# A change to a kernel

A Trainium2 kernel in Tile for eight cores. Each change is traced through the code before it is run; then its result is given, and at the end why.

## The inputs

From the reference program:

~~~python
kernel_name = 'mk_prb_d1_jaxref_r8_5b882e'
~~~

The reference program's inputs, by name, type and shape, before any split over the cores:

~~~text
L0_attn_x: bfloat16 [16, 256, 128]
L0_attn_Wq: bfloat16 [128, 128]
L0_attn_bq: bfloat16 [128]
L0_attn_Wk: bfloat16 [128, 128]
L0_attn_bk: bfloat16 [128]
L0_attn_Wv: bfloat16 [128, 128]
L0_attn_bv: bfloat16 [128]
L0_attn_Wo: bfloat16 [128, 128]
L0_attn_bo: bfloat16 [128]
L0_attn_phase_modulators: bfloat16 [16, 16]
L0_attn_interference_weights: bfloat16 [16]
L0_ffn_gate_w: bfloat16 [8, 128]
L0_ffn_w1: bfloat16 [8, 128, 512]
L0_ffn_b1: bfloat16 [8, 512]
L0_ffn_w2: bfloat16 [8, 512, 128]
L0_ffn_b2: bfloat16 [8, 128]
~~~

## The kernel

This version passes the check below. Parts that the changes do not touch are left out, as marked.

~~~python
import numpy as np
import concourse.bass as bass
import concourse.tile as tile
from concourse import mybir
from concourse.masks import make_identity
DT = mybir.dt
ALU = mybir.AluOpType
ACT = mybir.ActivationFunctionType
AX = mybir.AxisListType
BF, F32, I32, I16 = DT.bfloat16, DT.float32, DT.int32, DT.int16
ALL = ("core_a", "core_b", "hbm")
NB, SEQ, EMB = 16, 256, 128
NT = NB * SEQ // 128
WL, HD, HPC = 16, 8, 2
NE, DFF, CAP = 8, 512, 640
CB = 8
CT = CB * 2
PIECES = ((0, 0, 2), (0, 2, 8), (1, 0, 8), (0, 8, 16), (1, 8, 14), (1, 14, 16))
SENDS = {3: (0, 8), 4: (8, 14), 5: (14, 16)}
# ... lines 20 to 30 stand in the diff
        self.eng, self.cost, self.t = eng, cost, 0.0
    def __getattr__(self, name):
        call = getattr(self.eng, name)
        def issue(**kw):
            self.t += self.cost(name, kw)
            return call(**kw)
        return issue
def _fast(ap):
    return ap is None or (ap.dtype in (BF, I16) and "PSUM" not in str(ap.space))
def vector_cost(name, kw):
# ... lines 41 to 43 left out
    if name == "reciprocal":
        return 65.0 + 6.25 * n
    ptr = 60.0 if any(not isinstance(kw.get(z), (int, float, type(None))) for z in ("scalar1", "scalar2", "scalar")) else 0.0
    if name == "tensor_copy":
        return 65.0 + (0.53 if kw["in_"].dtype in (BF, I16) else 1.04) * n
# ... lines 49 to 69 left out
def kernel(tc, ins, outs):
    nc = tc.nc
    ins = {k: v[tuple(slice(None) for _ in v.shape)] for k, v in ins.items()}
    V, G = Paced(nc.vector, vector_cost), Paced(nc.gpsimd, pool_cost)
    S, PE = nc.scalar, nc.tensor
    x = ins["L0_attn_x"]
    out = outs[0][:, :, :]
    groups = [list(range(8))]
# ... lines 78 to 88 left out
    ):
        xs = cp.tile([128, NT, EMB], BF, name="xs")
        xv = x.rearrange("b (t p) e -> p (b t) e", p=128)
        wqk = cp.tile([128, 128], BF, name="wqk")
        bqk = cp.tile([128, 1], BF, name="bqk")
        wv = cp.tile([128, HPC * HD], BF, name="wv")
# ... lines 95 to 97 left out
        xo = cp.tile([128, 4, EMB], BF, name="xo")
        gw = cp.tile([NE, EMB], BF, name="gw")
        b1r = cp.tile([32, 128], BF, name="b1r")
        b2r = cp.tile([NE, EMB], BF, name="b2r")
        bvc = cp.tile([128, 1], BF, name="bvc")
        bor = cp.tile([1, EMB], BF, name="bor")
        wo = cp.tile([128, EMB], BF, name="wo")
        w1s = cp.tile([128, NE, DFF], BF, name="w1s")
        w2s = cp.tile([128, NE, 4, EMB], BF, name="w2s")
        ident = cp.tile([128, 128], BF, name="ident")
        v9 = cp.tile([128, NT, HPC, HD + 1], BF, name="v9")
# ... lines 109 to 121 left out
        iw16 = cp.tile([128, WL], F32, name="iw16")
        def rest_of_loads():
            for a, b in ((4, 10), (10, 16), (16, 24), (24, 32)):
                nc.sync.dma_start(out=xs[:, a:b, :], in_=xv[:, a:b, :])
            nc.sync.dma_start(out=gw[:], in_=ins["L0_ffn_gate_w"])
            nc.sync.dma_start(out=b1r[:], in_=ins["L0_ffn_b1"].rearrange("e (j f) -> (e j) f", f=128))
            nc.sync.dma_start(out=b2r[:], in_=ins["L0_ffn_b2"])
            nc.sync.dma_start(out=bvc[:], in_=ins["L0_attn_bv"].unsqueeze(1))
            nc.sync.dma_start(out=bor[:], in_=ins["L0_attn_bo"].unsqueeze(0))
            nc.sync.dma_start(out=wo[:], in_=ins["L0_attn_Wo"])
            nc.sync.dma_start(out=w1s[:], in_=ins["L0_ffn_w1"].rearrange("e d f -> d e f"))
            for e in range(NE):
                nc.sync.dma_start(out=w2s[:, e], in_=ins["L0_ffn_w2"][e].rearrange("(j p) d -> p j d", p=128))
        def constants():
            nc.sync.dma_start(out=xs[:, 0:4, :], in_=xv[:, 0:4, :])
            nc.scalar.dma_start(out=pm[:], in_=ins["L0_attn_phase_modulators"].unsqueeze(0).broadcast_to([128, WL, HPC]))
            for j, nm in enumerate(("L0_attn_Wq", "L0_attn_Wk")):
                nc.sync.dma_start(out=wst[:, j], in_=ins[nm])
            nc.vector.memset(warm[:], 0.0)
            S.activation(out=warm[:], in_=warm[:], func=ACT.Sin)
            nc.vector.memset(bqk[:], 0.0)
            for j, nm in enumerate(("L0_attn_bq", "L0_attn_bk")):
                for h in range(HPC):
                    nc.sync.dma_start(out=bqk[64 * j + 32 * h : 64 * j + 32 * h + HD, :],
                                      in_=ins[nm][h * HD : (h + 1) * HD].unsqueeze(1))
            nc.sync.dma_start(out=wv[:], in_=ins["L0_attn_Wv"])
            nc.sync.dma_start(out=iwb[:], in_=ins["L0_attn_interference_weights"].unsqueeze(0).broadcast_to([128, WL]))
            nc.gpsimd.memset(wqk[:], 0.0)
            make_identity(nc, ident[:])
            G.tensor_copy(out=pmf[:].rearrange("p (h w) -> p w h", h=HPC), in_=pm[:])
            G.tensor_scalar(out=ki[:], in0=pmf[:], scalar1=float(1 / np.pi), scalar2=None, op0=ALU.mult)
            G.tensor_copy(out=kf[:], in_=ki[:])
            for c in (3.140625, float(np.pi - 3.140625)):
                G.tensor_scalar(out=k2[:], in0=kf[:], scalar1=c, scalar2=None, op0=ALU.mult)
                G.tensor_tensor(out=pmf[:], in0=pmf[:], in1=k2[:], op=ALU.subtract)
            S.activation(out=sn[:], in_=pmf[:], func=ACT.Sin)
            S.activation(out=warm[:], in_=warm[:], func=ACT.Exp)
            for j in range(2):
                G.tensor_copy(out=wqk[:, 64 * j : 64 * j + 64].rearrange("p (h c) -> p h c", h=2)[:, :, 0:HD],
                              in_=wst[:, j].rearrange("p (h d) -> p h d", h=HPC))
            G.tensor_tensor(out=sn[:], in0=sn[:], in1=sn[:], op=ALU.mult)
            G.tensor_scalar(out=scl[:], in0=sn[:], scalar1=-SCALE, scalar2=SCALE, op0=ALU.mult, op1=ALU.add)
            G.tensor_scalar(out=scb[:], in0=scl[:], scalar1=float(128.0 / np.log(2.0)), scalar2=None, op0=ALU.mult)
            nc.gpsimd.memset(v9[:], 1.0)
            nc.gpsimd.memset(hsel[:], 0.0)
            for h in range(HPC):
                nc.gpsimd.memset(hsel[32 * h : 32 * h + 32, h : h + 1], 1.0)
            G.tensor_scalar(out=iw16[:], in0=iwb[:], scalar1=1.0 / WL, scalar2=None, op0=ALU.mult)
        def ln_stats(src, n, tag):
# ... lines 171 to 176 stand in the diff
            V.tensor_tensor(out=df[:], in0=st[:, :, 1], in1=st[:, :, 4], op=ALU.subtract)
            vs = wp.tile([128, n], F32, name="vs" + tag)
            V.tensor_tensor(out=vs[:], in0=st[:, :, 2], in1=st[:, :, 5], op=ALU.add)
            V.tensor_tensor(out=df[:], in0=df[:], in1=df[:], op=ALU.mult)
            V.scalar_tensor_tensor(out=vs[:], in0=df[:], scalar=32.0, in1=vs[:], op0=ALU.mult, op1=ALU.add)
            V.tensor_scalar(out=vs[:], in0=vs[:], scalar1=1.0 / 128, scalar2=1e-5, op0=ALU.mult, op1=ALU.add)
            yi = wp.tile([128, n], I32, name="yi" + tag)
            V.tensor_scalar(out=yi[:], in0=vs[:].bitcast(I32), scalar1=1, scalar2=None, op0=ALU.arith_shift_right)
            V.tensor_scalar(out=yi[:], in0=yi[:], scalar1=-1.0, scalar2=float(0x5F3759DF), op0=ALU.mult, op1=ALU.add)
            rs = wp.tile([128, n], F32, name="rs" + tag)
            y = yi[:].bitcast(F32)
            for it in range(3):
                t = wp.tile([128, n], F32, name="nt" + tag)
                V.scalar_tensor_tensor(out=t[:], in0=y, scalar=-0.5, in1=y, op0=ALU.mult, op1=ALU.mult)
                V.tensor_tensor(out=t[:], in0=t[:], in1=vs[:], op=ALU.mult)
                V.scalar_tensor_tensor(out=rs[:], in0=t[:], scalar=1.5, in1=y, op0=ALU.add, op1=ALU.mult)
# ... lines 193 to 247 stand in the diff
            sq = wp.tile([64, 2, 512], BF, name="ge")
            V.tensor_tensor(out=sq[:, 0], in0=qT[:, cols], in1=qT[:, cols], op=ALU.mult)
            V.tensor_tensor(out=sq[:, 1], in0=kT[:, cols], in1=kT[:, cols], op=ALU.mult)
            pn = ps_m.tile([128, 4, 2, HPC], F32, name="mm")
            for t in range(4):
                for j in range(2):
                    PE.matmul(pn[:, t, j], lhsT=sq[:, j, 128 * t : 128 * t + 128], rhs=hsel[:], start=True, stop=True)
            yield
            V.tensor_copy(out=nrm[:, g : g + 4], in_=pn[:])
        def check_range():
            nb16 = cp.tile([128, NT * 2 * HPC], BF, name="nb16")
            V.tensor_scalar(out=nb16[:], in0=nrm[:].rearrange("p t j h -> p (t j h)"), scalar1=1.01, scalar2=None, op0=ALU.mult)
            pn = ps_m.tile([128, 128], BF, name="mm")
            PE.transpose(pn[:], nb16[:], ident[:])
            nmx = cp.tile([128, 1], BF, name="nmx")
            V.tensor_reduce(out=nmx[:], in_=pn[:], axis=AX.X, op=ALU.max)
            pr1 = ps_m.tile([1, 128], BF, name="mm")
            PE.transpose(pr1[:], nmx[:], ident[:])
            bm = cp.tile([1, NB, 2, HPC], F32, name="bm")
            pv4 = pr1[:].rearrange("p (b t j) -> p b t j", b=NB, t=2)
            row = cp.tile([1, NB, 2, 2 * HPC], F32, name="nrow")
            V.tensor_copy(out=row[:], in_=pv4)
            V.tensor_tensor(out=bm[:].rearrange("p b j h -> p b (j h)"), in0=row[:, :, 0], in1=row[:, :, 1], op=ALU.max)
            bp = cp.tile([1, NB, HPC], F32, name="bp")
            V.tensor_tensor(out=bp[:], in0=bm[:, :, 0], in1=bm[:, :, 1], op=ALU.mult)
            ok = cp.tile([1, NB, HPC], F32, name="okr")
            V.tensor_scalar(out=ok[:], in0=bp[:], scalar1=(SMAX / SCALE) ** 2, scalar2=None, op0=ALU.is_le)
            okm = cp.tile([1, 1], F32, name="okm")
# ... lines 276 to 299 stand in the diff
            onesb = cp.tile([128, 128], BF, name="onesb")
            nc.gpsimd.memset(onesb[:], 1.0)
            tri = cp.tile([128, 128], BF, name="tri")
            nc.gpsimd.memset(tri[:], 1.0)
            nc.gpsimd.affine_select(out=tri[:], in_=tri[:], compare_op=ALU.is_ge, fill=0.0, base=0,
                            pattern=[[1, 128]], channel_multiplier=-1)
            lt = cp.tile([128, 8, 8], F32, name="lt")
            nc.gpsimd.memset(lt[:], 1.0)
            nc.gpsimd.affine_select(out=lt[:], in_=lt[:], compare_op=ALU.is_gt, fill=0.0, base=0,
                            pattern=[[1, 8], [-1, 8]], channel_multiplier=0)
            sel = cp.tile([128, 8], F32, name="sel")
            G.tensor_copy(out=sel[:].unsqueeze(1), in_=lt[:, bass.ds(pid, 1), :])
            ewt = cp.tile([128, NE], F32, name="ewt")
# ... lines 313 to 319 stand in the diff
                                scalar2=nm[:, t : t + 1], op0=ALU.mult, op1=ALU.add)
            yield
            for g in range(0, NT, 8):
                two = norms(g), norms(g + 4)
                for z in two:
                    next(z)
                yield
                for z in two:
                    next(z, None)
            yield
            check_range()
            yield
            pg = ps_m.tile([128, 512], BF, name="mm")
            PE.transpose(pg[:, 0:NE], gw[:], ident[0:NE, 0:NE])
            PE.transpose(pg[:, 128:160], b1r[:], ident[0:32, 0:32])
            gT = cp.tile([128, NE], BF, name="gT")
            V.tensor_copy(out=gT[:], in_=pg[:, 0:NE])
            b1s = cp.tile([128, 32], F32, name="b1s")
            V.tensor_copy(out=b1s[:], in_=pg[:, 128:160])
            pt = ps_m.tile([128, 512], BF, name="mm")
            for t in range(4):
                PE.transpose(pt[:, 128 * t : 128 * t + 128], xo[:, t, :], ident[:])
            xoT = cp.tile([128, 512], BF, name="xoT")
            V.tensor_copy(out=xoT[:], in_=pt[:])
            pt2 = ps_m.tile([128, 512], BF, name="mm")
            for t in range(4):
                PE.transpose(pt2[:, 128 * t : 128 * t + 128], xno[:, t, :], ident[:])
            xnoT = cp.tile([128, 512], BF, name="xnoT")
            V.tensor_copy(out=xnoT[:], in_=pt2[:])
            yield
            pl = ps_m.tile([128, 5, NE], F32, name="mm")
            for t in range(4):
                PE.matmul(pl[:, t], lhsT=xoT[:, 128 * t : 128 * t + 128], rhs=gT[:], start=True, stop=True)
            PE.matmul(pl[:, 4], lhsT=onesb[:], rhs=gT[:], start=True, stop=True)
            gs = cp.tile([128, NE], F32, name="gs")
            V.tensor_scalar(out=gs[:], in0=pl[:, 4], scalar1=-0.5, scalar2=None, op0=ALU.mult)
            lgt = cp.tile([128, 4, NE], F32, name="lgt")
            for t in range(4):
                V.scalar_tensor_tensor(out=lgt[:, t], in0=gs[:], scalar=sm[:, t : t + 1], in1=pl[:, t], op0=ALU.mult, op1=ALU.add)
            V.tensor_tensor(out=lgt[:], in0=lgt[:], in1=rs[:].unsqueeze(2).broadcast_to([128, 4, NE]), op=ALU.mult)
            mx = cp.tile([128, 4], F32, name="mx")
            V.tensor_reduce(out=mx[:], in_=lgt[:], axis=AX.X, op=ALU.max)
            V.tensor_tensor(out=lgt[:], in0=lgt[:], in1=mx[:].unsqueeze(2).broadcast_to([128, 4, NE]), op=ALU.subtract)
            mk = cp.tile([128, 4, NE], F32, name="mk")
            V.scalar_tensor_tensor(out=mk[:], in0=lgt[:], scalar=0.0, in1=ewt[:].unsqueeze(1).broadcast_to([128, 4, NE]),
                                   op0=ALU.is_equal, op1=ALU.mult)
            fm = cp.tile([128, 4], F32, name="fm")
            V.tensor_reduce(out=fm[:], in_=mk[:], axis=AX.X, op=ALU.max)
            mkb = cp.tile([128, 4, NE], BF, name="mkb")
            V.tensor_tensor(out=mkb[:], in0=mk[:], in1=fm[:].unsqueeze(2).broadcast_to([128, 4, NE]), op=ALU.is_equal)
            for _ in range(2):
                yield
            ex = cp.tile([128, 4, NE], F32, name="ex")
            S.activation(out=ex[:], in_=lgt[:], func=ACT.Exp)
            zz = cp.tile([128, 4], F32, name="zz")
            V.tensor_reduce(out=zz[:], in_=ex[:], axis=AX.X, op=ALU.add)
            pr = cp.tile([128, 4], F32, name="pr")
            V.reciprocal(out=pr[:], in_=zz[:])
            yield
            pc = ps_m.tile([128, 5, NE], F32, name="mm")
            for t in range(4):
                PE.matmul(pc[:, 4], lhsT=onesb[:], rhs=mkb[:, t], start=(t == 0), stop=(t == 3))
            for t in range(4):
                for t2 in range(t + 1):
                    PE.matmul(pc[:, t], lhsT=(tri if t2 == t else onesb)[:], rhs=mkb[:, t2], start=(t2 == 0), stop=(t2 == t))
            V.tensor_copy(out=cnt[:, 0:NE], in_=pc[:, 4])
            rk = cp.tile([128, 4, NE], F32, name="rk")
            V.tensor_copy(out=rk[:], in_=pc[:, 0:4])
            cnt_all = cp.tile([128, 8, NE + 1], F32, name="cnt_all")
            with tc.collective(replica_groups=groups, shared_outs=[cnt_all[:]], sems=1) as cc:
                inc = cc.remote_dma_broadcast_einops(cnt_all[:], cnt[:], remote_sem=cc.sems[0], repeat="R p f -> S p R f")
                cc.wait_inc(cc.sems[0], inc, acquire=[cnt_all[:]])
            yield
            off = cp.tile([128, 8, NE], F32, name="off")
            for _ in range(3):
                yield
            V.tensor_reduce(out=flag[:], in_=cnt_all[0:1, :, NE], axis=AX.X, op=ALU.max)
            V.tensor_tensor(out=off[:], in0=cnt_all[:, :, 0:NE], in1=sel[:].unsqueeze(2).broadcast_to([128, 8, NE]), op=ALU.mult)
            offs = cp.tile([128, NE], F32, name="offs")
            V.tensor_reduce(out=offs[:], in_=off[:].rearrange("p r e -> p e r"), axis=AX.X, op=ALU.add)
            V.tensor_tensor(out=rk[:], in0=rk[:], in1=offs[:].unsqueeze(1).broadcast_to([128, 4, NE]), op=ALU.add)
            gate = cp.tile([128, 4, NE], F32, name="gate")
            V.scalar_tensor_tensor(out=gate[:], in0=rk[:], scalar=CAP + 0.5, in1=mkb[:], op0=ALU.is_lt, op1=ALU.mult)
            V.tensor_tensor(out=gate[:], in0=gate[:], in1=pr[:].unsqueeze(2).broadcast_to([128, 4, NE]), op=ALU.mult)
            bvr = cp.tile([128, 128], BF, name="bvr")
            V.tensor_scalar(out=bvr[:], in0=onesb[:], scalar1=bvc[:], scalar2=None, op0=ALU.mult)
            pb = ps_m.tile([128, 2, EMB], F32, name="mm")
            PE.matmul(pb[:, 0], lhsT=bvr[:], rhs=wo[:], start=True, stop=True)
            PE.matmul(pb[:, 1], lhsT=onesb[0:1, :], rhs=bor[:], start=True, stop=True)
            crow = cp.tile([128, EMB], F32, name="crow")
            V.tensor_scalar(out=crow[:], in0=pb[:, 0], scalar1=siw[:], scalar2=None, op0=ALU.mult)
            V.tensor_tensor(out=crow[:], in0=crow[:], in1=pb[:, 1], op=ALU.add)
            acc = cp.tile([128, 4, EMB], F32, name="macc")
            G.tensor_tensor(out=acc[:], in0=xo[:], in1=crow[:].unsqueeze(1).broadcast_to([128, 4, EMB]), op=ALU.add)
# ... lines 414 to 439 stand in the diff
            yield
        comb = cp.tile([128, NT, HPC, HD], BF, name="comb")
        ov = out.rearrange("b (t p) e -> p (b t) e", p=128)
        bav = base_all[:].rearrange("p r t e -> p (r t) e")
        def finish(b0, b1):
# ... lines 445 to 482 stand in the diff
        making = [0] * len(PIECES)
        held = 0
        cur, act = 0, 0.0
        def choose():
            t = max(V.t, G.t, act)
            for i in range(max(cur, 1), min(cur + 2, len(PIECES))):
                h, b0, b1 = PIECES[i]
                nw = CB // (b1 - b0)
                if not all((h, b) in traced for b in range(b0, b1)) or hi[i] - lo[i] < (4 if nw > 1 else 2) * nw:
                    continue
                need = 3.0 * nw * (b1 - b0) * 2 * SEQ + MARGIN
                if i > cur or t + need < act + (hi[i] - lo[i] - 1 - nw) * unit[i]:
                    return i, nw
            return None
        def offload():
            nonlocal held
            todo = []
            def start():
                nonlocal held
                if not todo:
                    pick = choose() if held < 2 else None
                    if pick is None:
                        return None
                    i, nw = pick
                    h, b0, b1 = PIECES[i]
                    nb = b1 - b0
                    hi[i] -= nw
                    making[i] += 1
                    held += 1
                    E = eo.tile([128, CB, 2, SEQ], BF, name="Eo")
                    ws = list(range(hi[i], hi[i] + nw))
                    item = [i, ws, E, nw * nb]
                    if nw == 1:
                        parts = [[(c, ws[0], c, nb // 2)] for c in (0, nb // 2)]
# ... lines 517 to 523 stand in the diff
                    col = h * WL + w
# ... lines 525 to 555 stand in the diff
                          start=(k0 + z == 0), stop=(k0 + z == WL - 1))
        def piece_done(i, accp):
            nonlocal fit
            h, b0, b1 = PIECES[i]
            V.tensor_copy(out=comb[:, 2 * b0 : 2 * b1, h, :], in_=accp.rearrange("p (t d) -> p t d", d=HD))
# ... lines 561 to 567 stand in the diff
            nb = b1 - b0
            n2 = 2 * nb
            gsz = min(8, 512 // (n2 * 9))
            accp = ps_a.tile([128, CT * HD], F32, name="accp")[:, 0 : n2 * HD]
# ... lines 572 to 578 stand in the diff
                    npv += 1
                    if cur >= 3 and npv % 2:
                        pv = ps_s.tile([128, gn * n2, HD + 1], F32, name="ps")
                    else:
                        pv = ps_pv.tile([128, gn * n2, HD + 1], F32, name="pv")
                    group.clear()
                group.append(w)
                for b in range(nb):
                    for qt in range(2):
# ... lines 588 to 609 stand in the diff
                    w = lo[cur]
                    lo[cur] += 1
                    E = ep.tile([128, CB, 2, SEQ], BF, name="E")
                    S.activation(out=E[:, 0:nb], in_=s_ap, func=ACT.Exp, scale=scl[:, h * WL + w : h * WL + w + 1])
                    V.t, G.t = max(V.t, act), max(G.t, act)
# ... lines 615 to 622 stand in the diff
                while ready[cur] and (ready[cur][0][0] + MARGIN < act or lo[cur] == hi[cur]):
                    _, ws, E = ready[cur].pop(0)
                    held -= 1
# ... lines 626 to 636 stand in the diff
                zs = cp.tile([128, HPC, 2, SEQ], F32, name="w2s")
                zqk = cp.tile([HD, HPC, 2, SEQ], BF, name="w1s")
                sb, ac = {}, {}
                for h in range(HPC):
                    zq, zk = zqk[:, h, 0], zqk[:, h, 1]
                    V.tensor_copy(out=zq, in_=qT[32 * h : 32 * h + HD, bass.ds(b * SEQ, SEQ)])
                    V.tensor_copy(out=zk, in_=kT[32 * h : 32 * h + HD, bass.ds(b * SEQ, SEQ)])
                    for qt in range(2):
                        ps = ps_s.tile([128, 2, SEQ], F32, name="ps")
                        PE.matmul(ps[:, 0], lhsT=zq[:, 128 * qt : 128 * qt + 128], rhs=zk, start=True, stop=True)
                        sb[h, qt] = zs[:, h, qt]
                        V.tensor_copy(out=sb[h, qt], in_=ps[:, 0])
                        ac[h, qt] = cp.tile([128, HD], F32, name=f"za{h}{qt}")
                        nc.vector.memset(ac[h, qt][:], 0.0)
                with tc.For_i(0, WL, 1) as w:
                    for h in range(HPC):
                        for qt in range(2):
                            def zt(name, dt=F32, n=SEQ):
                                return wp.tile([128, n], dt, name=name)
                            t, u, kq = zt("ge"), zt("ht0"), zt("ht1", I32)
                            V.tensor_scalar(out=t[:], in0=sb[h, qt], scalar1=scl[:, bass.ds(w + h * WL, 1)], scalar2=None, op0=ALU.mult)
# ... lines 658 to 662 left out
                            for c in (6.28125, float(2 * np.pi - 6.28125)):
                                V.scalar_tensor_tensor(out=u[:], in0=kf2[:], scalar=-c, in1=u[:], op0=ALU.mult, op1=ALU.add)
                            S.activation(out=u[:], in_=u[:], func=ACT.Sin, scale=0.5)
                            V.tensor_tensor(out=u[:], in0=u[:], in1=u[:], op=ALU.mult)
                            V.tensor_scalar(out=u[:], in0=u[:], scalar1=-2.0, scalar2=1.0, op0=ALU.mult, op1=ALU.add)
                            V.tensor_tensor(out=t[:], in0=t[:], in1=u[:], op=ALU.mult)
                            mxw = zt("r", F32, 1)
                            V.tensor_reduce(out=mxw[:], in_=t[:], axis=AX.X, op=ALU.max)
                            V.tensor_scalar(out=mxw[:], in0=mxw[:], scalar1=-1.0, scalar2=None, op0=ALU.mult)
                            e = zt("ht3", BF)
                            S.activation(out=e[:], in_=t[:], func=ACT.Exp, bias=mxw[:])
                            pe2 = ps_m.tile([128, 2, 128], BF, name="mm")
                            for kt in range(2):
                                PE.transpose(pe2[:, kt], e[:, 128 * kt : 128 * kt + 128], ident[:])
                            eT = wp.tile([128, 2, 128], BF, name="p0")
                            V.tensor_copy(out=eT[:], in_=pe2[:])
                            pvz = ps_pv.tile([128, HD + 1], F32, name="pv")
                            for kt in range(2):
                                PE.matmul(pvz[:], lhsT=eT[:, kt], rhs=v9[:, bass.ds(b * 2 + kt, 1), h, :], start=(kt == 0), stop=(kt == 1))
                            rz = zt("r", F32, 1)
                            V.reciprocal(out=rz[:], in_=pvz[:, HD : HD + 1])
                            V.tensor_tensor(out=rz[:], in0=rz[:], in1=iw16[:, bass.ds(w, 1)], op=ALU.mult)
                            V.scalar_tensor_tensor(out=ac[h, qt][:], in0=pvz[:, 0:HD], scalar=rz[:], in1=ac[h, qt][:],
# ... lines 686 to 692 left out
~~~

## The check

Each version is built for the chip and then run in the instruction-level simulator with its race detector on. The run must end, and the outputs must be finite and agree with the reference within bounds. A version can fail by a data race, a semaphore race, a deadlock, NaN or inf, wrong values, a read of memory that it has not written, or a refusal by the build. The simulator fills memory that was never written with NaN and refuses most reads of bytes that still belong to an earlier tile. Tile gives a tile its slot at its first write; tiles of one tag take their slots in the order in which the code first writes them, while other ready work may be reordered; a deadlock over slots is found when the kernel is built.

## Change 1, to the kernel above

~~~diff
--- before.py
+++ after.py
@@ -20,11 +20,16 @@
 SCALE = 1.0 / float(np.sqrt(HD))
 SMAX = 72.0
 KERR = 2.7e-18 * 1000000.0
-PUMP = {0: (0, 1, 3, 5, 8, 10, 12), 1: (0, 2, 4, 6, 8), 2: (1, 3, 5, 7)}
+SIDE = {
+    (0, 0): "L4 A4 A8 A12", (0, 1): "P0", (0, 2): "Q0", (0, 6): "B4", (0, 7): "X4 B8", (0, 8): "C4 X8", (0, 9): "D4 C8 B12",
+    (0, 10): "D8 X12", (0, 11): "C12", (0, 12): "D12",
+    (1, 0): "P4 L16", (1, 1): "Q4 P8 M16", (1, 2): "Q8 P12 A16", (1, 3): "Q12 B16 A20", (1, 4): "X16", (1, 5): "C16 B20 A24",
+    (1, 6): "D16 X20", (1, 7): "C20 B24 A28", (1, 8): "D20 X24", (1, 9): "C24 B28", (1, 10): "D24 X28", (1, 11): "C28",
+    (1, 12): "D28",
+    (2, 1): "P16", (2, 2): "Q16 P20", (2, 3): "Q20 P24", (2, 4): "Q24 P28", (2, 5): "Q28",
+}
 KR, KA, KB = 128.05771367, 2.38083855e-3, 0.47034186e-5
-DEFER = 4
-HASTE = 30
-AHEAD = 3000.0
+AHEAD = 0.0
 MARGIN = 2500.0
 class Paced:
     def __init__(self, eng, cost):
@@ -171,6 +176,7 @@
             st = wp.tile([128, n, 6], F32, name="st" + tag)
             for t in range(n):
                 V.bn_stats(out=st[:, t, :], in_=src[:, t, :])
+            yield
             sm = wp.tile([128, n], F32, name="sm" + tag)
             V.tensor_tensor(out=sm[:], in0=st[:, :, 1], in1=st[:, :, 4], op=ALU.add)
             df = wp.tile([128, n], F32, name="df" + tag)
@@ -193,55 +199,82 @@
                 y = rs[:]
             nm = wp.tile([128, n], F32, name="nm" + tag)
             V.scalar_tensor_tensor(out=nm[:], in0=sm[:], scalar=-0.5, in1=rs[:], op0=ALU.mult, op1=ALU.mult)
-            return sm, rs, nm
+            yield sm, rs, nm
+        traced = set()
         qT = cp.tile([64, NT * 128], BF, name="qT")
         kT = cp.tile([64, NT * 128], BF, name="kT")
         ssb = {}
         traced = set()
-        def scores(g, h, first=False):
+        st = {}
+        def scores(g, h):
+            st["ps", g] = []
             for b in (g // 2, g // 2 + 1):
-                key = (h, b // CB)
-                if key not in ssb:
-                    ssb[key] = sp.tile([128, CB, 2, SEQ], F32, name="s")
                 ps = ps_s.tile([128, 2, SEQ], F32, name="ps")
                 for kt in range(2):
                     PE.matmul(ps[:, kt], lhsT=kT[32 * h : 32 * h + HD, (2 * b + kt) * 128 : (2 * b + kt + 1) * 128],
                               rhs=qT[32 * h : 32 * h + HD, b * SEQ : (b + 1) * SEQ], start=True, stop=True)
+                st["ps", g].append(ps)
+        def scores_out(g, h, first=False):
+            for b, ps in zip((g // 2, g // 2 + 1), st["ps", g]):
+                key = (h, b // CB)
+                if key not in ssb:
+                    ssb[key] = sp.tile([128, CB, 2, SEQ], F32, name="s")
                 if first:
                     V.tensor_copy(out=ssb[key][:, b % CB, 0], in_=ps[:, 0])
                     S.copy(out=ssb[key][:, b % CB, 1], in_=ps[:, 1])
                 else:
                     V.tensor_copy(out=ssb[key][:, b % CB], in_=ps[:])
                 traced.add((h, b))
-        def qkv(g, rs, nm, i0, first=False):
-            xn = wp.tile([128, 4, EMB], BF, name="xn")
-            for t in range(4):
-                i = i0 + t
-                if first and t % 2:
-                    S.activation(out=xn[:, t, :], in_=xs[:, g + t, :], func=ACT.Identity, scale=rs[:, i : i + 1],
-                                 bias=nm[:, i : i + 1])
-                else:
-                    (V if first else G).tensor_scalar(out=xn[:, t, :], in0=xs[:, g + t, :], scalar1=rs[:, i : i + 1],
-                                                      scalar2=nm[:, i : i + 1], op0=ALU.mult, op1=ALU.add)
-            pt = ps_m.tile([128, 512], BF, name="mm")
-            for t in range(4):
-                PE.transpose(pt[:, 128 * t : 128 * t + 128], xn[:, t, :], ident[:])
-            xnT = wp.tile([128, 512], BF, name="xnT")
-            V.tensor_copy(out=xnT[:], in_=pt[:])
-            pq = ps_m.tile([128, 512], F32, name="mm")
-            PE.matmul(pq[:], lhsT=wqk[:], rhs=xnT[:], start=True, stop=True)
-            for o in ((0, 256), (256, 512)) if first else ((0, 512),):
-                cols = slice(g * 128 + o[0], g * 128 + o[1])
-                V.tensor_scalar(out=qT[:, cols], in0=pq[0:64, o[0] : o[1]], scalar1=bqk[0:64, :], scalar2=None, op0=ALU.add)
-                if first:
-                    S.activation(out=kT[:, cols], in_=pq[64:128, o[0] : o[1]], func=ACT.Identity, bias=bqk[64:128, :])
-                else:
-                    V.tensor_scalar(out=kT[:, cols], in0=pq[64:128, :], scalar1=bqk[64:128, :], scalar2=None, op0=ALU.add)
-            scores(g, 0, first)
-            pvv = ps_m.tile([128, 4, HPC, HD], F32, name="mm")
-            for t in range(4):
-                PE.matmul(pvv[:, t], lhsT=xnT[:, t * 128 : (t + 1) * 128], rhs=wv[:], start=True, stop=True)
-            V.tensor_copy(out=v9[:, g : g + 4, :, 0:HD], in_=pvv[:])
+        def stage(kind, g, first=False):
+            if kind == "L":
+                n = {0: 4, 4: 12, 16: 16}[g]
+                it = ln_stats(xs[:, g : g + n, :], n, f"_{g}")
+                st["ln"] = it if g == 16 else list(it)[-1]
+                st["g0"] = g
+                if g == 16:
+                    next(it)
+            elif kind == "M":
+                st["ln"] = list(st["ln"])[-1]
+            elif kind == "A":
+                _, rs, nm = st["ln"]
+                xn = st["xn", g] = wp.tile([128, 4, EMB], BF, name="xn")
+                for t in range(4):
+                    i = g - st["g0"] + t
+                    if first and t % 2:
+                        S.activation(out=xn[:, t, :], in_=xs[:, g + t, :], func=ACT.Identity, scale=rs[:, i : i + 1],
+                                     bias=nm[:, i : i + 1])
+                    else:
+                        (V if first else G).tensor_scalar(out=xn[:, t, :], in0=xs[:, g + t, :], scalar1=rs[:, i : i + 1],
+                                                          scalar2=nm[:, i : i + 1], op0=ALU.mult, op1=ALU.add)
+            elif kind == "B":
+                pt = st["pt", g] = ps_m.tile([128, 512], BF, name="mm")
+                for t in range(4):
+                    PE.transpose(pt[:, 128 * t : 128 * t + 128], st["xn", g][:, t, :], ident[:])
+            elif kind == "X":
+                xnT = st["xnT", g] = wp.tile([128, 512], BF, name="xnT")
+                V.tensor_copy(out=xnT[:], in_=st["pt", g][:])
+                pq = st["pq", g] = ps_m.tile([128, 512], F32, name="mm")
+                PE.matmul(pq[:], lhsT=wqk[:], rhs=xnT[:], start=True, stop=True)
+            elif kind == "C":
+                pq = st["pq", g]
+                for o in ((0, 256), (256, 512)) if first else ((0, 512),):
+                    cols = slice(g * 128 + o[0], g * 128 + o[1])
+                    V.tensor_scalar(out=qT[:, cols], in0=pq[0:64, o[0] : o[1]], scalar1=bqk[0:64, :], scalar2=None, op0=ALU.add)
+                    if first:
+                        S.activation(out=kT[:, cols], in_=pq[64:128, o[0] : o[1]], func=ACT.Identity, bias=bqk[64:128, :])
+                    else:
+                        V.tensor_scalar(out=kT[:, cols], in0=pq[64:128, :], scalar1=bqk[64:128, :], scalar2=None, op0=ALU.add)
+                scores(g, 0)
+                pvv = st["pvv", g] = ps_m.tile([128, 4, HPC, HD], F32, name="mm")
+                for t in range(4):
+                    PE.matmul(pvv[:, t], lhsT=st["xnT", g][:, t * 128 : (t + 1) * 128], rhs=wv[:], start=True, stop=True)
+            elif kind == "D":
+                scores_out(g, 0, first)
+                V.tensor_copy(out=v9[:, g : g + 4, :, 0:HD], in_=st["pvv", g][:])
+            elif kind == "P":
+                scores(g, 1)
+            elif kind == "Q":
+                scores_out(g, 1)
         nrm = cp.tile([128, NT, 2, HPC], F32, name="nrm")
         def norms(g):
             cols = slice(g * 128, g * 128 + 512)
@@ -276,24 +309,6 @@
             V.tensor_reduce(out=okm[:], in_=ok[:].rearrange("p b h -> p (b h)"), axis=AX.X, op=ALU.min)
             nc.vector.memset(cnt[:, NE : NE + 1], 0.0)
             V.tensor_scalar(out=cnt[0:1, NE : NE + 1], in0=okm[:], scalar1=-1.0, scalar2=1.0, op0=ALU.mult, op1=ALU.add)
-        def prologue():
-            _, rs, nm = ln_stats(xs[:, 4:16, :], 12, "_b")
-            yield
-            for g in (4, 8, 12):
-                qkv(g, rs, nm, g - 4)
-                yield
-            for g in (0, 4, 8):
-                scores(g, 1)
-                yield
-            scores(12, 1)
-            _, rs, nm = ln_stats(xs[:, 16:32, :], 16, "_c")
-            yield
-            for g in (16, 20, 24, 28):
-                qkv(g, rs, nm, g - 16)
-                yield
-            for g in (16, 20, 24, 28):
-                scores(g, 1)
-                yield
         base = cp.tile([128, 4, EMB], BF, name="base")
         base_all = cp.tile([128, 8, 4, EMB], BF, name="base_all")
         def moe():
@@ -313,7 +328,7 @@
             nc.gpsimd.iota(ewt[:], pattern=[[-1, NE]], base=NE, channel_multiplier=0, allow_small_or_imprecise_dtypes=True)
             siw = cp.tile([128, 1], F32, name="siw")
             V.tensor_reduce(out=siw[:], in_=iw16[:], axis=AX.X, op=ALU.add)
-            sm, rs, nm = ln_stats(xo[:], 4, "_o")
+            sm, rs, nm = list(ln_stats(xo[:], 4, "_o"))[-1]
             xno = wp.tile([128, 4, EMB], BF, name="xn")
             for t in range(4):
                 G.tensor_scalar(out=xno[:, t, :], in0=xo[:, t, :], scalar1=rs[:, t : t + 1],
@@ -414,26 +429,35 @@
             yield
             for e in range(NE):
                 hts = []
-                for j in range(4):
+                def hidden(j):
                     ph = ps_m.tile([128, 512], F32, name="mm")
                     PE.matmul(ph[:], lhsT=w1s[:, e, 128 * j : 128 * j + 128], rhs=xnoT[:], start=True, stop=True)
+                    return j, ph
+                def relu(j, ph):
                     ht = wp.tile([128, 512], BF, name=f"ht{j}")
                     V.tensor_scalar(out=ht[:], in0=ph[:], scalar1=b1s[:, 4 * e + j : 4 * e + j + 1], scalar2=0.0,
                                     op0=ALU.add, op1=ALU.max)
                     hts.append(ht)
-                    if j == 1:
-                        yield
+                two = [hidden(0), hidden(1)]
                 yield
+                for z in two:
+                    relu(*z)
+                two = [hidden(2), hidden(3)]
+                yield
+                for z in two:
+                    relu(*z)
                 py = ps_m.tile([128, 4, EMB], F32, name="mm")
-                PE.matmul(py[:], lhsT=ident[0:NE, e : e + 1].broadcast_to([NE, 128]), rhs=b2r[:].unsqueeze(1).broadcast_to([NE, 4, EMB]), start=True, stop=False)
+                PE.matmul(py[:], lhsT=ident[0:NE, e : e + 1].broadcast_to([NE, 128]),
+                          rhs=b2r[:].unsqueeze(1).broadcast_to([NE, 4, EMB]), start=True, stop=False)
                 for t in range(4):
                     for j in range(4):
                         PE.matmul(py[:, t], lhsT=hts[j][:, 128 * t : 128 * t + 128], rhs=w2s[:, e, j], start=False,
                                   stop=(t == 3 and j == 3))
+                yield
                 ge = wp.tile([128, 4, EMB], F32, name="ge")
                 V.tensor_tensor(out=ge[:], in0=py[:], in1=gate[:, :, e : e + 1].broadcast_to([128, 4, EMB]), op=ALU.mult)
                 G.tensor_tensor(out=(base if e == NE - 1 else acc)[:], in0=ge[:], in1=acc[:], op=ALU.add)
-                yield
+            yield
             with tc.collective(replica_groups=groups, shared_outs=[base_all[:]], sems=1) as cc:
                 inc = cc.remote_dma_broadcast_einops(base_all[:], base[:], remote_sem=cc.sems[0], repeat="R p t f -> S p R t f")
                 cc.wait_inc(cc.sems[0], inc, acquire=[base_all[:]])
@@ -445,38 +469,50 @@
             n = 2 * (b1 - b0)
             cTA = cp.tile([128, 2, CT * 128], BF, name="xs")
             cT, cA = cTA[0:16, 0, 0 : n * 128], cTA[:, 1, 0 : n * 128]
-            for g in range(0, n, 4):
-                pt = ps_m.tile([16, 512], BF, name="mm")
-                for t in range(4):
-                    PE.transpose(pt[:, 128 * t : 128 * t + 128], comb[:, 2 * b0 + g + t].rearrange("p h d -> p (h d)"), ident[:])
-                V.tensor_copy(out=cT[:, g * 128 : (g + 4) * 128], in_=pt[:])
+            pts = []
+            for g in range(0, n + 4, 4):
+                if g < n:
+                    pt = ps_m.tile([16, 512], BF, name="mm")
+                    for t in range(4):
+                        PE.transpose(pt[:, 128 * t : 128 * t + 128], comb[:, 2 * b0 + g + t].rearrange("p h d -> p (h d)"), ident[:])
+                    pts.append((g, pt))
+                if g:
+                    g2, pt = pts.pop(0)
+                    V.tensor_copy(out=cT[:, g2 * 128 : (g2 + 4) * 128], in_=pt[:])
+                    yield
             with tc.collective(replica_groups=groups, shared_outs=[cA], sems=1) as cc:
                 inc = cc.remote_dma_broadcast_einops(cA, cT, remote_sem=cc.sems[0], repeat="R p f -> S (R p) f")
                 cc.wait_inc(cc.sems[0], inc, acquire=[cA])
-            for _ in range(4):
+            for _ in range(5):
                 yield
             for _ in mit:
                 pass
-            for g in range(0, n, 4):
-                po = ps_m.tile([128, 4, EMB], F32, name="mm")
-                for t in range(4):
-                    PE.matmul(po[:, t], lhsT=cA[:, (g + t) * 128 : (g + t + 1) * 128], rhs=wo[:], start=True, stop=True)
-                ot = wp.tile([128, 4, EMB], BF, name="ot")
-                V.tensor_tensor(out=ot[:], in0=po[:], in1=bav[:, 2 * b0 + g : 2 * b0 + g + 4, :], op=ALU.add)
-                nc.sync.dma_start(out=ov[:, 2 * b0 + g : 2 * b0 + g + 4, :], in_=ot[:])
-                yield
+            pos = []
+            for g in range(0, n + 4, 4):
+                if g < n:
+                    po = ps_m.tile([128, 4, EMB], F32, name="mm")
+                    for t in range(4):
+                        PE.matmul(po[:, t], lhsT=cA[:, (g + t) * 128 : (g + t + 1) * 128], rhs=wo[:], start=True, stop=True)
+                    pos.append((g, po))
+                if g:
+                    g2, po = pos.pop(0)
+                    ot = wp.tile([128, 4, EMB], BF, name="ot")
+                    V.tensor_tensor(out=ot[:], in0=po[:], in1=bav[:, 2 * b0 + g2 : 2 * b0 + g2 + 4, :], op=ALU.add)
+                    nc.sync.dma_start(out=ov[:, 2 * b0 + g2 : 2 * b0 + g2 + 4, :], in_=ot[:])
+                    yield
         ET = mybir.EngineType
         with tc.manual_schedule(engines={ET.DVE, ET.Pool, ET.Activation, ET.PE, ET.SP}):
             constants()
-            _, rs0, nm0 = ln_stats(xs[:, 0:4, :], 4, "_a")
+            stage("L", 0)
             rest_of_loads()
-            qkv(0, rs0, nm0, 0, True)
+            for kind in "ABXCD":
+                stage(kind, 0, True)
             pid = nc.gpsimd.partition_id()
             for w in range(WL):
                 G.tensor_scalar(out=idw[:, w], in0=ident[:], scalar1=iw16[:, w : w + 1], scalar2=0.0, op0=ALU.mult, op1=ALU.add)
             nc.gpsimd.dma_start(out=xo[:], in_=x[bass.ds(pid * 2, 2), :, :].rearrange("b (t p) e -> p (b t) e", p=128))
         tc.no_sync_barrier()
-        pit, mit, fit = prologue(), moe(), iter(())
+        mit, fit = moe(), iter(())
         unit = [187.0 + 0.833 * (b1 - b0) * 2 * SEQ for _, b0, b1 in PIECES]
         lo, hi = [0] * len(PIECES), [WL] * len(PIECES)
         ready = [[] for _ in PIECES]
@@ -517,7 +553,9 @@
                     else:
                         parts = [[(z * nb, ws[z], 0, nb) for z in range(a, a + nw // 2)] for a in (0, nw // 2)]
                     todo.extend((item, half, half is parts[-1]) for half in parts)
-                (i, ws, E, _), half, last = todo.pop(0)
+                item, half, last = todo.pop(0)
+                i, ws, E, _ = item
+                G.t = max(G.t, V.t - 4000.0)
                 h, b0, b1 = PIECES[i]
                 for c, w, b, k in half:
                     o = b0 % CB + b
@@ -525,31 +563,46 @@
                     G.tensor_scalar(out=E[:, c : c + k].bitcast(I16), in0=ssb[(h, b0 // CB)][:, o : o + k],
                                     scalar1=scb[:, col : col + 1], scalar2=127.0 * 128.0, op0=ALU.mult, op1=ALU.add)
                 c0, c1 = half[0][0], half[-1][0] + half[-1][3]
-                return i, ws, E, c1 - c0, E[:, c0:c1].bitcast(I16), last
-            nxt = None
+                return item, c1 - c0, E[:, c0:c1].bitcast(I16), last, G.t
+            nxt, old = None, None
             while True:
                 nxt = nxt or start()
-                if nxt is None:
+                if nxt is None and old is None:
                     yield False
                     continue
-                i, ws, E, hb, n, last = nxt
-                m = xw.tile([128, CB // 2, 2, SEQ], I16, name="m")[:, 0:hb]
-                t = xw.tile([128, CB // 2, 2, SEQ], BF, name="t")[:, 0:hb]
-                g = xw.tile([128, CB // 2, 2, SEQ], BF, name="g")[:, 0:hb]
-                V.tensor_scalar(out=m, in0=n, scalar1=127, scalar2=None, op0=ALU.bitwise_and)
-                (G if G.t < V.t else V).tensor_scalar(out=t, in0=m, scalar1=1.0, scalar2=-KR, op0=ALU.mult, op1=ALU.add)
-                (G if G.t < V.t + 2000.0 else V).tensor_scalar(out=g, in0=m, scalar1=KB, scalar2=KA, op0=ALU.mult, op1=ALU.add)
-                yield True
-                nxt = start()
-                V.tensor_tensor(out=t, in0=t, in1=m, op=ALU.mult)
-                yield True
-                V.tensor_tensor(out=t, in0=t, in1=g, op=ALU.mult)
-                yield True
-                V.tensor_tensor(out=n, in0=n, in1=t, op=ALU.add)
-                if last:
-                    making[i] -= 1
-                    ready[i].append((max(V.t, G.t), ws, E))
-                yield True
+                new = None
+                if nxt is not None:
+                    item, hb, n, last, nfin = nxt
+                    m = xw.tile([128, CB // 2, 2, SEQ], I16, name="m")[:, 0:hb]
+                    t = xw.tile([128, CB // 2, 2, SEQ], BF, name="t")[:, 0:hb]
+                    g = xw.tile([128, CB // 2, 2, SEQ], BF, name="g")[:, 0:hb]
+                    V.t = max(V.t, nfin)
+                    V.tensor_scalar(out=m, in0=n, scalar1=127, scalar2=None, op0=ALU.bitwise_and)
+                    G.t = max(G.t, V.t)
+                    et = G if G.t < V.t + 500.0 else V
+                    et.tensor_scalar(out=t, in0=m, scalar1=1.0, scalar2=-KR, op0=ALU.mult, op1=ALU.add)
+                    tfin = et.t
+                    eg = G if G.t < V.t + 4000.0 else V
+                    eg.tensor_scalar(out=g, in0=m, scalar1=KB, scalar2=KA, op0=ALU.mult, op1=ALU.add)
+                    new = item, n, m, t, g, last, tfin, eg.t
+                    nxt = start()
+                    yield True
+                if old is not None:
+                    item, n, m, t, g, last, _, gfin = old
+                    V.t = max(V.t, gfin)
+                    V.tensor_tensor(out=t, in0=t, in1=g, op=ALU.mult)
+                    yield True
+                    V.tensor_tensor(out=n, in0=n, in1=t, op=ALU.add)
+                    if last:
+                        making[item[0]] -= 1
+                        ready[item[0]].append((V.t, item[1], item[2]))
+                    yield True
+                if new is not None:
+                    item, n, m, t, g, last, tfin, _ = new
+                    V.t = max(V.t, tfin)
+                    V.tensor_tensor(out=t, in0=t, in1=m, op=ALU.mult)
+                    yield True
+                old = new
         def accumulate(accp, p, ws, n2, k0):
             for z, w in enumerate(ws):
                 PE.matmul(accp, lhsT=idw[:, w], rhs=p[:, z * n2 : (z + 1) * n2].rearrange("p t d -> p (t d)"),
@@ -561,7 +614,9 @@
             if i in SENDS:
                 fit = finish(*SENDS[i])
                 next(fit)
-        later, steps, pv, npv = [], 0, None, 0
+        norms_due, sums, pv, npv = [], [], None, 0
+        order = tc.manual_schedule(engines={ET.DVE, ET.Pool, ET.Activation, ET.PE})
+        order.__enter__()
         oit = offload()
         V.t = G.t = 0.0
         for cur, (h, b0, b1) in enumerate(PIECES):
@@ -572,7 +627,12 @@
             s_ap = ssb[(h, b0 // CB)][:, b0 % CB : b0 % CB + nb]
             group = []
             def slot(k, w, E):
-                nonlocal pv, npv, steps
+                nonlocal pv, npv
+                for z in SIDE.get((cur, k), "").split():
+                    stage(z[0], int(z[1:]))
+                if (cur, k) >= (1, 13):
+                    next(mit, None)
+                next(fit, None)
                 j = k % gsz
                 gn = min(gsz, WL - (k - j))
                 if j == 0:
@@ -588,22 +648,33 @@
                         for kt in range(2):
                             PE.matmul(pv[:, j * n2 + 2 * b + qt], lhsT=E[:, b, kt, 128 * qt : 128 * qt + 128],
                                       rhs=v9[:, 2 * (b0 + b) + kt, h, :], start=(kt == 0), stop=(kt == 1))
+                while sums:
+                    fn, *args = sums.pop(0)
+                    fn(*args)
                 if j == gn - 1:
-                    with tc.high_priority(offset=HASTE):
-                        r = wp.tile([128, 56], F32, name="r")[:, 0 : gn * n2]
-                        V.reciprocal(out=r, in_=pv[:, :, HD])
-                        p = wp.tile([128, 56, HD], BF, name=f"p{npv % 2}")[:, 0 : gn * n2]
-                        V.tensor_tensor(out=p, in0=pv[:, :, 0:HD], in1=r.unsqueeze(2).broadcast_to([128, gn * n2, HD]), op=ALU.mult)
-                    later.append((steps + DEFER, accumulate, (accp, p, list(group), n2, k - j)))
-                steps += 1
-                while later and later[0][0] <= steps:
-                    _, fn, args = later.pop(0)
-                    fn(*args)
-                if k in PUMP.get(cur, ()):
-                    next(pit)
-                elif cur:
-                    next(mit, None)
-                next(fit, None)
+                    norms_due.append((act + 50.0 * n2 + 200.0, pv, gn, n2, accp, list(group), k - j))
+                    if k == WL - 1:
+                        norms_due.append((act, None, cur, accp))
+            def normalise():
+                _, pv, *args = norms_due.pop(0)
+                if pv is None:
+                    sums.append((piece_done, *args))
+                    return
+                gn, n2, accp, ws, k0 = args
+                r = wp.tile([128, 56], F32, name="r")[:, 0 : gn * n2]
+                V.reciprocal(out=r, in_=pv[:, :, HD])
+                p = wp.tile([128, 56, HD], BF, name=f"p{k0 // 3 % 2}")[:, 0 : gn * n2]
+                V.tensor_tensor(out=p, in0=pv[:, :, 0:HD], in1=r.unsqueeze(2).broadcast_to([128, gn * n2, HD]), op=ALU.mult)
+                sums.append((accumulate, accp, p, ws, n2, k0))
+            def pace(until):
+                while V.t < until:
+                    if norms_due and norms_due[0][0] <= V.t:
+                        normalise()
+                    elif not next(oit):
+                        if norms_due and norms_due[0][0] <= until:
+                            V.t = norms_due[0][0]
+                        else:
+                            break
             k = 0
             while k < WL:
                 if lo[cur] < hi[cur]:
@@ -615,8 +686,7 @@
                     act += unit[cur]
                     slot(k, w, E)
                     k += 1
-                    while V.t < act + AHEAD and next(oit):
-                        pass
+                    pace(act + AHEAD)
                 else:
                     while not ready[cur]:
                         assert making[cur] and next(oit)
@@ -626,11 +696,15 @@
                     for z, w in enumerate(ws):
                         slot(k, w, E[:, z * nb : (z + 1) * nb])
                         k += 1
-            later.append((steps + DEFER + 1, piece_done, (cur, accp)))
-        for _, fn, args in later:
-            fn(*args)
+        while norms_due or sums:
+            if norms_due:
+                normalise()
+            while sums:
+                fn, *args = sums.pop(0)
+                fn(*args)
         for _ in fit:
             pass
+        order.__exit__(None, None, None)
         fv = nc.values_load(flag[0:1, 0:1], min_val=0, max_val=1)
         with tc.If(fv != 0):
             with tc.For_i(0, NB, 1) as b:
~~~

### Trace

1. Hunks in order.
- `SIDE` replaces `PUMP`; `DEFER` and `HASTE` go; `AHEAD` becomes 0.
- `ln_stats` becomes a generator yielding None, then `sm, rs, nm`; tags become `_0`, `_4`, `_16`, `_o`.
- `scores` writes two `ps` tiles and `scores_out` copies them to `ssb`; `qkv` becomes stages L, M, A, B, X, C, D, P, Q on tags `xn`, `xnT`, `mm`, `ps`.
- `prologue` goes.
- `moe` holds two `mm` tiles across a yield, then `py`.
- `finish` holds one `pt` or `po` across a yield.
- The offload keeps `old` and `new` on `m`, `t`, `g`.
- `norms_due`, `sums` and `pace` replace `later`; the main loop runs under `manual_schedule` for DVE, Pool, Activation and PE. Pool sizes are unchanged and unprinted.

2. Generators. `list(ln_stats(...))[-1]` drops the None and takes the tuple. For `L16`, `next(it)` emits the `bn_stats`, and `M16` at (1,1) runs the rest. `A16` comes at (1,2). `A12` indexes `i = 12 - 4 + t`, at most 11 of 12 columns. `g0` changes to 16 at (1,0), after the last A of the earlier set. The inner `st` tile is local to `ln_stats`, so it does not hide the dict `st`.

3. Is every score written before use? D0 runs before the loop and D4, D8, D12 at (0,9), (0,10), (0,12), so piece 1 has batches 2 to 7. Q0 is at (0,2) and Q4, Q8, Q12 at (1,1) to (1,3), before piece 2. D16 to D28 end at (1,12), before piece 3. Q16 to Q28 end at (2,5), before piece 4. The same D stages fill `v9`. `choose` still tests `traced`, which is now filled only in `scores_out`.

4. Engine order is now program order, so each slot wait must end without an instruction queued behind it. Take `ps`: C writes two, D reads two. At (0,9) the string is "D4 C8 B12", so D4 releases before C8 writes. At (1,1) it is "Q4 P8 M16". At most two are live.

5. `mm` in the stages. At (0,7), X4 reads `pt4` and writes `pq4`, and B8 writes `pt8`. At (0,8), C4 reads `pq4` before writing `pvv4`; X8 reads `pt8` before `pq8`. At (0,9), D4 reads `pvv4`, C8 trades `pq8` for `pvv8`, B12 adds `pt12`. Two remain live at each trip, and (1,5) "C16 B20 A24" likewise.

6. `xn` at (0,0): A4, A8, A12 make three tiles before B4 at (0,6). With two slots, Pool would wait at A12 for PE's B4. Could B4 wait on later Pool work? The offload begins only when piece 1 is fully `traced`, at (0,12), so no Vector instruction before B4 needs a later Pool one. No cycle there. After that A20 follows B16's predecessors, and A24 at (1,5) follows B16, so two slots are enough.

7. The `s` tag is ordered (0,0), (1,0), (0,1), (1,1). D16 at (1,6) takes the third while piece 1 still reads (0,0). Two slots would block Vector until later exponentials; three suffice, since Q16 at (2,2) comes after piece 1's last exponential. The pool line is left out; this order of first writes is also the removed code's.

8. Offload. The new `t` and `g` are written before the old `t` is read by `n = n + t`. The tag therefore needs two slots; one slot would stop Vector on itself wherever `et` or `eg` is `V`. The `xw` count is not printed. Arithmetic: new gives `t*m`, the next trip gives `t*g`, then the add; the same product as before. With `nxt` None and `old` present the loop drains `old`, and `ready` is filled after the add of the last half. `E` is limited by `held < 2`, and a pop precedes the next `start()`.

9. `pace` and `normalise`. A group entry has seven fields, which match `gn, n2, accp, ws, k0`. The piece-end entry yields `cur, accp`, matching `piece_done(i, accp)`. With n2 = 16, gsz = 3, k0 = 0, 3, ..., 15; with n2 = 12, gsz = 4; with n2 = 4, gsz = 8. `r` needs at most 48 of 56 columns. For k0 = 8 and 12 the tag is `p0` twice, yet the intervening slots emit `accumulate`. `start` is set only where `k0 + z == 0`, and `sums` keeps order, so the bank is cleared once per piece. The loop ends because `V.t` rises, an entry is popped, or it breaks.

10. `pv` lifetime: a group is due at `act + 50*n2 + 200`, beyond this `pace`, so it is normalised after the next slot; two tiles are live. In the tail branch no `pace` runs. In piece 2, if slots 12 to 15 were all offloaded, groups 9-11, 12-14 and 15 would be live together. With two `pv` slots PE could then wait behind a later normalisation while a same-slot `mit` copy on Vector waits for PE. `held < 2` and the early pop make four tail slots unlikely. Twelve groups precede piece 3, so its first has `npv` = 13 and uses `ps`.

11. `finish` beside `moe`. `mit` starts at (1,13), so 35 steps precede piece 4. About 16 yields lead to the expert loop; step 36 leaves the second hidden pair of e = 6, step 37 leaves `py`. Piece 3 completes around slot 1, step 37: `py`, `pt0`, then `pt4` after `pt0`'s copy. Next, e = 7 writes two `ph` while `pt4` is live, and `pt4`'s copy is emitted in that slot's `fit` step. With three slots this always moves. With two, `pt8` waits for the next slot's `relu`, and Vector has only offload work between; a cycle needs an `E` freed by the blocked PE slot. Had completion met a hidden pair with two slots, the copy of `pt0` would precede the `relu` and block it.

12. `xs` reuse: finish(0, 8) takes 4 + 5 + 4 yields, inside piece 4's 16 slots, so its `cA` reads are emitted before finish(8, 14) writes. For n = 4 the loop visits g = 0 and 4 and copies once. `for _ in mit` precedes the `bav` read.

13. Weighing. Values, coverage and first writes hold. The riskiest new accesses are slot waits under fixed order: `t` and `g` held over two trips, and `pt` beside the hidden pair. The stage strings keep at most two live `mm` or `ps` tiles, with "D4 C8 B12" closing the tightest. No certain cycle follows from printed lines; a deadlock through a small pool is the leading alternative. The forecast is a pass, with moderate confidence.

Verdict before the run: it passes the check (chance of passing: 60 in 100).

### Result

The version deadlocked.

~~~text
concourse.bass_interp.DeadlockException: Deadlock detected!
Tile pv_637 (needed by I-638, InstMatmult from kernel.py::649) is waiting for a slot of tag 'pv' (without tag= or offset=, a tile's tag is its name) of pool 'ps_pv' (bufs=2); all of that tag's slots are held by pv_367, pv_488.
Tile E_770 (needed by I-771, InstActivation from kernel.py::684) is waiting for a slot of tag 'E' (without tag= or offset=, a tile's tag is its name) of pool 'epool' (bufs=3); all of that tag's slots are held by E_612, E_662, E_723.
If the tiles on a line above must be live at the same time, raise bufs= for their tag or give some of them another tag.
Core 0, ins I-639, InstMatmult from kernel.py::649 deadlocked waiting for instruction I-638, InstMatmult from kernel.py::649 to start in instruction I-639
Core 0, ins I-640, InstMatmult from kernel.py::649 deadlocked waiting for instruction I-639, InstMatmult from kernel.py::649 to start in instruction I-640
Core 0, ins I-644, InstMatmult from kernel.py::649 deadlocked waiting for instruction I-639, InstMatmult from kernels/tile_own_9
~~~

## Trying a fix

Piece 0 has `gsz` 8, so its groups hold `pv_367` and `pv_488`; `pv_637` is piece 1's first group, after `E_612`. `pace` tests `V.t < until` before it looks at `norms_due`. The stages at slots 8 to 12 likely carry `V.t` past `act`, so due groups stay queued. PE stops at I-638. Vector then reaches `Q8` at (1,2), whose `P8` at (1,1) lies behind I-638; the normalisations come later still. The E line is a consequence. Step 10 assumed the following `pace` always normalises. The repair must emit due groups even when Vector is ahead, and leave one outstanding before each new `pv`, the tail branch included. Adjacent normalisations can both use `p0`, so pending sums are issued before each `p`.

~~~diff
--- before.py
+++ after.py
@@ -637,4 +637,6 @@
                 gn = min(gsz, WL - (k - j))
                 if j == 0:
+                    while sum(z[1] is not None for z in norms_due) > 1:
+                        normalise()
                     npv += 1
                     if cur >= 3 and npv % 2:
@@ -662,4 +664,7 @@
                     return
                 gn, n2, accp, ws, k0 = args
+                while sums:
+                    fn, *rest = sums.pop(0)
+                    fn(*rest)
                 r = wp.tile([128, 56], F32, name="r")[:, 0 : gn * n2]
                 V.reciprocal(out=r, in_=pv[:, :, HD])
@@ -668,7 +673,9 @@
                 sums.append((accumulate, accp, p, ws, n2, k0))
             def pace(until):
-                while V.t < until:
+                while True:
                     if norms_due and norms_due[0][0] <= V.t:
                         normalise()
+                    elif V.t >= until:
+                        break
                     elif not next(oit):
                         if norms_due and norms_due[0][0] <= until:
~~~

Before any new `pv` write at most one older group is unread, so two slots suffice and its release precedes the write in program order. Draining `sums` emits each reader of `p` before the next `p`. The pace loop still ends by a pop, a later `V.t` or a break. The remaining risk is what the first fault hid: `mm` with two slots would fail where `finish` meets the hidden pair, and `xw` needs two. A pass is more likely than not. Chance of passing: 72 in 100.

The patched version passed the check.

The run confirms that the order now builds and the values hold; the patched version was not run on a chip. It cures the fault for the check. It gives up some deferral: a forced normalisation may come before its due time, and pending sums may go ahead of the next PV matmuls. The run of the patched version does not show that the drain in `normalise` is needed. `fit = finish(*SENDS[i])` still drops an unfinished `finish` if completions bunch; a drain belongs there.

## Why change 1 failed

The rule, from the message and the code: under a fixed engine order, the release of a reused slot must not be queued behind work that needs something the engine waiting for that slot issues only behind that wait. Before the change the reciprocal was emitted in the slot itself at `j == gn - 1`, under `tc.high_priority(offset=HASTE)`, and the main loop had no `manual_schedule`.

On a chip. The build stops while the instructions are being ordered, so no program exists and nothing reaches a chip.

The trace in hindsight. Step 10 failed: the group "is normalised after the next slot; two tiles are live". It took the due time as a guarantee. Step 9 likewise asked only why the loop ends, never whether it starts. Its claim that intervening slots emit `accumulate` between two `p0` tiles has the same gap: in the failing version one `pace` can normalise several overdue groups in a row, while `sums` is drained only in `slot` and in the final drain.

The heavy `SIDE` strings for (0, 8) to (0, 12), with `AHEAD = 0.0`, would have pointed to it. Their printed copies alone cost 3 × 1326 + 2 × 336, about 4650, against 5 × 1040 = 5200 for those five slots. Six 512-column `tensor_scalar` operations of C4, C8 and C12 come on top. Their cost stands in left-out lines, so it is inferred that the sum passes 5200; the message shows only that both tiles were still held.

Step 10 did see that three live `pv` tiles could block PE, but looked only at the tail branch and set it aside. The patched version bounds that case too, by its test at `j == 0`. Step 13's "No certain cycle follows" rested on this; it named `t`, `g` and `pt` as riskiest and left out `pv`.

The group counts in step 9 recount correctly. Step 11 misorders `finish`, though not in a way this deadlock turns on: `if g:` skips the copy at g = 0, so the transposes of `pt4` are emitted before the copy of `pt0`, not after it.

To carry over. When a change fixes engine order and defers the instruction that frees a pool slot to a paced loop, check the case in which the loop makes no trip, and look for what puts the release, in its own engine's order, ahead of any work that needs something the engine waiting for that slot issues only behind that wait.
